# A change to a kernel

A Trainium2 kernel in raw Bass. Each change is traced through the code before it is run; then its result is given, and at the end why.

## The inputs

From the reference program:

~~~python
kernel_name = 'mk_flamingo_gated_d4_seqx_r8_5f686c'
~~~

The reference program's inputs, by name, type and shape:

~~~text
x: float32 [8, 128, 512]
ctx_4096: float32 [8, 128, 512]
mask_BxSxS2_bk0: bool [8, 128, 128]
g_xattn: float32 [4]
g_ffn: float32 [4]
L0_xattn_position_bias: float32 [32, 128, 128]
L0_xattn_ln_weight: float32 [512]
L0_xattn_w_q: float32 [4096, 512]
L0_xattn_w_k: float32 [4096, 512]
L0_xattn_w_v: float32 [4096, 512]
L0_xattn_w_out: float32 [512, 4096]
L0_ffn_W_base: float32 [512, 512]
L0_ffn_b_base: float32 [512]
L0_ffn_W_router: float32 [8, 512]
L0_ffn_A_stack: float32 [8, 16, 512]
L0_ffn_B_stack: float32 [8, 512, 16]
L1_xattn_Wq: float32 [1536, 512]
L1_xattn_Wk: float32 [384, 512]
L1_xattn_Wv: float32 [384, 512]
L1_xattn_Wo: float32 [512, 1536]
L1_ffn_W_base: float32 [512, 512]
L1_ffn_b_base: float32 [512]
L1_ffn_W_gate: float32 [8, 512]
L1_ffn_A: float32 [8, 16, 512]
L1_ffn_B: float32 [8, 512, 16]
L2_xattn_Wq: float32 [512, 512]
L2_xattn_bq: float32 [512]
L2_xattn_Wk: float32 [512, 512]
L2_xattn_bk: float32 [512]
L2_ffn_weight_q: int32 [512, 512]
L2_ffn_scale: float32 [512, 8]
L2_ffn_zp: float32 [512, 8]
L2_ffn_bias: float32 [512]
L3_xattn_Wq: float32 [512, 512]
L3_xattn_bq: float32 [512]
L3_xattn_Wk: float32 [512, 128]
L3_xattn_bk: float32 [128]
L3_xattn_Wv: float32 [512, 128]
L3_xattn_bv: float32 [128]
L3_xattn_Wo: float32 [512, 512]
L3_xattn_bo: float32 [512]
L3_ffn_w_gate: float32 [256, 512]
L3_ffn_s_wgate: float32 [256]
L3_ffn_w_up: float32 [256, 512]
L3_ffn_s_wup: float32 [256]
L3_ffn_w_down: float32 [512, 256]
L3_ffn_s_wdown: float32 [512]
L3_ffn_inv_gate: float32 [512]
L3_ffn_inv_up: float32 [512]
L3_ffn_inv_inter: float32 [256]
~~~

## The kernel

This version passes the check below. Parts that the changes do not touch are left out, as marked.

~~~python
from contextlib import ExitStack
import concourse.bass as bass
from concourse import mybir
F32 = mybir.dt.float32
F32R = mybir.dt.float32r
BF16 = mybir.dt.bfloat16
U8 = mybir.dt.uint8
U32 = mybir.dt.uint32
I32 = mybir.dt.int32
ALU = mybir.AluOpType
ACT = mybir.ActivationFunctionType
AX_X = mybir.AxisListType.X
P = 128
NB = 8
D = 512
DC = D // P
NPAIR = NB // 2
PT2 = 2 * P
EPS = 1e-5
BIG = 1e30
SUM_FLOOR = 1e-30
H0 = 32
NHP = H0 // 2
NE, RANK = 8, 16
H1, KV1, HD1 = 16, 4, 96
G1 = H1 // KV1
NCH = 3
BLK = P - HD1
# ... lines 29 to 33 left out
QMAX = 127.0
ROUND = 12582912.0
SWIGLU_LIMIT = 10.0
NGROUP = 64
L0F, L1X, L1F, L2X, L2F, L3X, L3F = range(1, 8)
UNITS = 12
PASSES = ((0, 0), (0, 1), (1, 0))
def build(nc, A, out):
    with ExitStack() as ctx:
        sems = {}
        def S(name):
            if name not in sems:
                sems[name] = ctx.enter_context(nc.semaphore(name))
            return sems[name]
        def sb(stack, name, shape, dt=F32):
            return stack.enter_context(nc.sbuf_tensor(name, shape, dt))
        banks2 = [ctx.enter_context(nc.psum_tensor(f"banks{k}", [P, 2, 512], F32)) for k in range(4)]
        def bank(n):
            return banks2[n // 2][:, n % 2, :]
        x_res = sb(ctx, "x_res", [P, NB, D])
        ident = sb(ctx, "ident", [P, P])
# ... lines 55 to 64 left out
        cT = [sb(ctx_a, f"cT{l}", [P, DC, NB * P], F32R) for l in range(2)]
# ... lines 66 to 90 left out
        ctx_b = ExitStack()
        ctx_f = ExitStack()
        ffn = {}
        for f in ("f0", "f1"):
            ffn[f] = dict(ra=sb(ctx_f, f + "ra", [P, DC, NE + NE * RANK]), base=sb(ctx_f, f + "base", [P, DC, D]),
                          up=sb(ctx_f, f + "up", [P, D]))
        ctx_f.close()
        xh = sb(ctx_b, "xh", [P, 2, D], BF16)
        xs = sb(ctx_b, "xs", [P, 2, 2, D])
# ... lines 100 to 103 left out
        tb = {k: sb(ctx_b, "tb_" + k, [P, D]) for k in ("f0", "f1", "f2", "x3")}
        xn = sb(ctx_b, "xn", [P, 2, D])
        xnT = sb(ctx_b, "xnT", [P, DC, PT2])
        xb = sb(ctx_b, "xb", [P, 2, D])
        cTp = sb(ctx_b, "cTp", [P, DC, PT2])
        lg = sb(ctx_b, "lg", [P, 2, NE])
        m8 = sb(ctx_b, "m8", [P, 2, 8])
# ... lines 111 to 115 left out
        hs = sb(ctx_b, "hs", [P, 2, P])
        hsT = sb(ctx_b, "hsT", [P, 2, P])
# ... lines 118 to 120 left out
        ctx_1 = ExitStack()
        ctx_x = ExitStack()
        x_raw = sb(ctx_x, "x_raw", [P, NB, D])
        ctx_x.close()
        wq1 = sb(ctx_1, "wq1", [P, DC, H1 * HD1])
        wk1 = sb(ctx_1, "wk1", [P, DC, KV1 * HD1])
        wv1 = sb(ctx_1, "wv1", [P, DC, KV1 * HD1])
        wo1 = sb(ctx_1, "wo1", [P, NCH * KV1, D])
        q1 = sb(ctx_1, "q1", [HD1, H1, PT2])
        at1 = sb(ctx_1, "at1", [P, NCH * KV1, PT2])
        k1 = sb(ctx_1, "k1", [HD1, KV1, 2, 2 * P])
        v1 = sb(ctx_1, "v1", [P, 2, 2, KV1 * HD1])
# ... lines 133 to 147 left out
        sgu3 = sb(ctx_2, "sgu3", [P, 2, I3])
        sd3 = sb(ctx_2, "sd3", [P, D])
        ctx_p = ExitStack()
        wq2 = sb(ctx_p, "wq2", [P, DC, D])
        wk2 = sb(ctx_p, "wk2", [P, DC, D])
        bq2 = sb(ctx_p, "bq2", [P, DC])
        bk2 = sb(ctx_p, "bk2", [P, DC])
        w2q = sb(ctx_p, "w2q", [P, DC, D], I32)
        w2 = sb(ctx_p, "w2", [P, DC, D])
        sc2 = sb(ctx_p, "sc2", [P, DC, D])
        zp2 = sb(ctx_p, "zp2", [P, DC, D])
        ctk = sb(ctx_p, "ctk", [P, 2, D])
        q2 = sb(ctx_p, "q2", [P, DC, PT2])
        k2 = sb(ctx_p, "k2", [P, DC, PT2])
        p2 = sb(ctx_p, "p2", [P, 2, P])
        pT2 = sb(ctx_p, "pT2", [P, 2, P])
        ctx_p.close()
        ctx_p = ExitStack()
# ... lines 166 to 191 left out
        def row(ap):
            return ap.rearrange("(a n) -> a n", a=1).to_broadcast([P, ap.shape[0]])
        def pairs(eng, body):
            with eng.Fori(0, NPAIR - 1) as i:
                body(i)
            body(NPAIR - 1)
        def pairs_ahead(eng, body):
            with eng.Fori(0, NPAIR - 1) as i:
                body(i, False)
            body(NPAIR - 1, True)
        block = ctx.enter_context(nc.Block())
        @block.sync
        def _(sp):
            def load_w(m, n):
# ... lines 206 to 246 left out
            def load_ctx(i):
                sp.dma_start(cTp[:], A["ctxT"][:, :, bass.ds(i * PT2, PT2)]).then_inc(S("cT_ld"), 16)
# ... lines 249 to 254 left out
            load_ctx(0)
            sp.dma_start(tb["x3"][:], row(A["b_x3"])).then_inc(S("tb3_ld"), 16)
            sp.wait_ge(S("res"), NB)
            for t, n in ((wk1, "wk1"), (wv1, "wv1"), (wq1, "wq1"), (wo1, "wo1")):
                sp.dma_start(t[:], A[n]).then_inc(S("x1_ld"), 16)
            def next_ctx(n, i):
                sp.wait_ge(S("cT_used"), n)
                load_ctx(i)
            with sp.Fori(1, NPAIR) as i:
                next_ctx(i, i)
            sp.wait_ge(S("res"), NB * (L1X + 1))
            next_ctx(NPAIR, 0)
            for t, n in ((wq2, "wq2"), (wk2, "wk2"), (bq2, "bq2"), (bk2, "bk2")):
                sp.dma_start(t[:], A[n]).then_inc(S("x2_ld"), 16)
            sp.dma_start(ctk[:], A["ctx"][0:2].rearrange("b s d -> s b d")).then_inc(S("ctk_ld"), 16)
            sp.dma_start(w2q[:], A["w2q"]).then_inc(S("f2_ld"), 16)
            for c in range(DC):
                for h in range(2):
# ... lines 273 to 297 left out
        def _(pool):
# ... lines 299 to 327 left out
            def rsqrt(n):
                pool.wait_ge(S("var_ready"), n + 1)
                pool.tensor_tensor(rstd[:, 0:2], ve[:, 0:2], neg_half[:, 0:2], ALU.pow).then_inc(S("rstd_ready"), 1)
            def add_bias(L, i, t):
                for j in range(2):
                    pool.wait_ge(S("res"), NB * L + 2 * i + j - 1)
                    pool.tensor_tensor(xb[:, j, :], x_res[:, 2 * i + j, :], t[:], ALU.add).then_inc(S("xb_ready"), 1)
            rsqrt(0)
            pool.wait_ge(S("tb_ready"), 1)
            def ffn_pool(L, t):
                def body(i):
                    add_bias(L, i, t)
                    rsqrt(NPAIR * (L - 1) + i + 1)
                pairs(pool, body)
            def plain_pool(L):
                pairs(pool, lambda i: rsqrt(NPAIR * (L - 1) + i + 1))
            ffn_pool(L0F, tb["f0"])
            plain_pool(L1X)
            ffn_pool(L1F, tb["f1"])
            plain_pool(L2X)
            pool.wait_ge(S("res"), NB * (L2X + 1))
            pool.memset(kmask[:], 1.0)
            pool.memset(vbd[:], 0.0)
# ... lines 351 to 353 left out
            pool.drain()
            pool.affine_select(out=kmask[:], in_=kmask[:], compare_op=ALU.is_ge, fill=0.0, base=HD3 - 1,
                               pattern=[[HD3, 2], [2 * HD3, KV3 // 2]], channel_multiplier=-1).then_inc(S("kmask_ready"), 1)
            ffn_pool(L2F, tb["f2"])
            def f3_rsqrt(n):
                pool.wait_ge(S("f3_var"), n + 1)
                pool.tensor_tensor(rstd[:, 2:4], ve[:, 2:4], neg_half[:, 2:4], ALU.pow).then_inc(S("f3_rstd"), 1)
# ... lines 361 to 393 left out
        def _(act):
# ... lines 395 to 486 left out
            def store_xnT(L, i):
                for j in range(2):
                    act.wait_ge(S("tr"), NB * (L - 1) + 2 * i + j + 1)
                    act.activation(xnT[:, :, j * P:(j + 1) * P], bank(j).rearrange("p (c t) -> p c t", c=DC), ACT.Copy)\
                       .then_inc(S("xnT_ready"), 1)
            def store_next(L, i, last):
                store_xnT(L + 1 if last else L, 0 if last else i + 1)
            def ffn_act(L, f):
                def body(i, last):
                    for j in range(2):
                        act.wait_ge(S(f + "_top"), 2 * i + j + 1)
                        act.activation(e2[:, j, :], m8[:, j, 0:1], ACT.Exp, bias=m8[:, j, 1:2], scale=-1.0)\
                           .then_inc(S(f + "_e2"), 1)
                    for j in range(2):
                        act.wait_ge(S(f + "_hst"), 2 * i + j + 1)
                        act.activation(hsT[:, j, :], bank(2 + j)[:, 256:256 + P], ACT.Copy).then_inc(S(f + "_hsT"), 1)
                    store_next(L, i, last)
                pairs_ahead(act, body)
            def x1_act(i, last):
                for c in range(NCH):
                    act.wait_ge(S("k1_mm"), NCH * i + c + 1)
# ... lines 508 to 511 left out
                def queries(kv):
                    for c0, c1 in ((0, 2), (2, 3)):
                        act.wait_ge(S("q1_mm"), 8 * i + 2 * kv + c0 // 2 + 1)
                        src = bank(6 + c0 // 2).rearrange("p (c t) -> p c t", c=2)
                        act.activation(q1[:, G1 * kv + c0:G1 * kv + c1, :], src[0:HD1, 0:c1 - c0], ACT.Copy,
                                       scale=float(HD1) ** -0.5)
                        for c in range(c0, c1):
                            e = act.activation(q1[c * BLK:(c + 1) * BLK, G1 * kv + G1 - 1, :], src[HD1:P, c - c0], ACT.Copy,
                                               scale=float(HD1) ** -0.5)
                        e.then_inc(S("q1_ready"), 1)
                def probs(kv, b):
# ... lines 523 to 528 left out
                def probsT(kv, b):
                    act.wait_ge(S("x1_tp"), 2 * (8 * i + 2 * kv + b) + 1)
                    act.activation(pT1[:, 0, :], bank(0), ACT.Copy).then_inc(S("x1_pT0"), 1)
# ... lines 532 to 538 left out
                    probsT(kv, 1)
                store_next(L1X, i, last)
            def x2_act(i, last):
                for c in range(DC):
                    if c % 2 == 0:
                        act.wait_ge(S("q2_mm"), 2 * i + c // 2 + 1)
                    e = act.activation(q2[:, c, :], bank(2 + c // 2)[:, (c % 2) * PT2:(c % 2 + 1) * PT2], ACT.Identity,
                                       bias=bq2[:, c:c + 1], scale=float(D) ** -0.5)
# ... lines 547 to 572 left out
                def probsT(u):
                    for h in range(2):
                        act.wait_ge(S("x3_tp"), 2 * (U3 * i + u) + h + 1)
                        act.activation(pT3[:, u % 2, 4 * h:4 * h + 4, :], bank(h).rearrange("p (h t) -> p h t", h=4), ACT.Copy)\
                           .then_inc(S("x3_pT"), 1)
# ... lines 578 to 601 left out
                    act.activation(iT[:, j], bank(j)[:, 0:I3].rearrange("p (c t) -> p c t", c=IC3), ACT.Copy,
                                   bias=-ROUND).then_inc(S("f3_iT"), 1)
            store_xnT(L0F, 0)
            ffn_act(L0F, "f0")
            pairs_ahead(act, x1_act)
            ffn_act(L1F, "f1")
            act.wait_ge(S("bias_scaled"), 1)
            pairs_ahead(act, x2_act)
            pairs_ahead(act, lambda i, last: store_next(L2F, i, last))
# ... lines 611 to 620 left out
        def _(pe):
# ... lines 622 to 676 left out
                def turn(g):
                    pe.wait_ge(S("p_ready"), 4 * p + g + 1)
                    for t in range(4):
                        mm = pe.transpose(bank(4)[:, t * P:(t + 1) * P], sA[:, g % 2, t, :], ident[:])
                    mm.then_inc(S("tp"), 1)
# ... lines 682 to 758 left out
            def turn_half(L, i, j):
                pe.wait_ge(S("xn_ready"), NB * (L - 1) + 2 * i + j + 1)
                for c in range(DC):
                    mm = pe.transpose(bank(j)[:, c * P:(c + 1) * P], xn[:, j, c * P:(c + 1) * P], ident[:])
                mm.then_inc(S("tr"), 1)
            def turn_xn(L, i):
                for j in range(2):
                    turn_half(L, i, j)
            def turn_next(L, i, last):
                turn_xn(L + 1 if last else L, 0 if last else i + 1)
            def wait_xnT(L, i, j):
                pe.wait_ge(S("xnT_ready"), NB * (L - 1) + 2 * i + j + 1)
            def ffn_pe(L, f):
                w = ffn[f]
                def body(i, last):
                    for j in range(2):
                        wait_xnT(L, i, j)
                        for c in range(DC):
                            mm = pe.matmul(bank(2 + j)[:, 0:NE + P], xnT[:, c, j * P:(j + 1) * P], w["ra"][:, c, :],
                                           start=c == 0, stop=c == DC - 1)
                        mm.then_inc(S(f + "_ra"), 1)
                    for j in range(2):
                        pe.wait_ge(S("res"), NB * L + 2 * i + j - 1)
                        for c in range(DC):
                            pe.matmul(bank(4 + j), xnT[:, c, j * P:(j + 1) * P], w["base"][:, c, :],
                                      start=c == 0, stop=False)
                    for j in range(2):
                        pe.wait_ge(S(f + "_hs"), 2 * i + j + 1)
                        pe.transpose(bank(2 + j)[:, 256:256 + P], hs[:, j, :], ident[:]).then_inc(S(f + "_hst"), 1)
                    turn_next(L, i, last)
                    for j in range(2):
                        pe.wait_ge(S(f + "_hsT"), 2 * i + j + 1)
                        pe.matmul(bank(4 + j), hsT[:, j, :], w["up"][:], start=False, stop=True).then_inc(S(f + "_out"), 1)
                pe.wait_ge(S(f + "_ld"), 64)
                pairs_ahead(pe, body)
            def x1_pe(i, last):
# ... lines 795 to 805 left out
                def queries(kv, c0, c1):
                    for k in range(c0, c1):
                        n = (NCH * kv + k) * P
                        for c in range(DC):
                            mm = pe.matmul(bank(6 + k // 2)[:, (k % 2) * PT2:(k % 2 + 1) * PT2], wq1[:, c, n:n + P],
                                           xnT[:, c, :], start=c == 0, stop=c == DC - 1)
                        if k > 0:
                            mm.then_inc(S("q1_mm"), 1)
                pe.wait_ge(S("res"), NB * L1X + 2 * i)
                queries(0, 0, NCH)
                for b in range(2):
                    for s, t in enumerate((cTp, xnT)):
                        if 2 * b + s < NCH:
# ... lines 819 to 824 left out
                def scores(kv, b):
                    for h in range(G1):
                        mm = pe.matmul(bank(2 + 2 * b + h // 2)[:, (h % 2) * PT2:(h % 2 + 1) * PT2],
                                       q1[:, G1 * kv + h, b * P:(b + 1) * P], k1[:, kv, b, :], start=True, stop=True)
                    mm.then_inc(S("x1_s"), 1)
                def turn(kv, b):
                    n = 8 * i + 2 * kv + b
# ... lines 832 to 870 left out
                turn_next(L1X, i, last)
                pe.wait_ge(S("x1_at"), 8 * i + 8)
                project(1, 0, NCH * KV1)
            def x2_product(i, w, t, b0, done):
                for oc in range(DC):
                    for c in range(DC):
                        mm = pe.matmul(bank(b0 + oc // 2)[:, (oc % 2) * PT2:(oc % 2 + 1) * PT2],
                                       w[:, c, oc * P:(oc + 1) * P], t[:, c, :], start=c == 0, stop=c == DC - 1)
                    if oc % 2 == 1:
                        mm.then_inc(S(done), 1)
            def x2_keys(i):
                pe.wait_ge(S("cT_ld"), 16 * (NPAIR + i + 1))
                x2_product(i, wk2, cTp, 4, "k2_mm")
                pe.drain().then_inc(S("cT_used"), 1)
            def x2_pe(i, last):
                wait_xnT(L2X, i, 1)
                x2_product(i, wq2, xnT, 2, "q2_mm")
                pe.wait_ge(S("q2_ready"), 2 * i + 2)
                pe.wait_ge(S("k2_ready"), 4 * i + 4)
                pe.wait_ge(S("res"), NB * L2X + 2 * i)
                for j in range(2):
                    for c in range(DC):
# ... lines 893 to 902 left out
                for j in range(2):
                    pe.wait_ge(S("x2_pT"), 2 * i + j + 1)
                    pe.matmul(bank(6 + j), pT2[:, j, :], ctk[:, j, :], start=True, stop=True).then_inc(S("x2_out"), 1)
            def f2_pe(i, last):
                for j in range(2):
                    wait_xnT(L2F, i, j)
                    pe.wait_ge(S("res"), NB * L2F + 2 * i + j - 1)
                    for c in range(DC):
                        mm = pe.matmul(bank(4 + j), xnT[:, c, j * P:(j + 1) * P], w2[:, c, :], start=c == 0, stop=c == DC - 1)
                    mm.then_inc(S("f2_out"), 1)
                    turn_half(L3X if last else L2F, 0 if last else i + 1, j)
            def x3_keys_values(i):
# ... lines 915 to 1007 left out
                    mm.then_inc(S("f3_out"), 1)
            turn_xn(L0F, 0)
            ffn_pe(L0F, "f0")
            pe.wait_ge(S("x1_ld"), 64)
            pairs_ahead(pe, x1_pe)
            ffn_pe(L1F, "f1")
            pe.wait_ge(S("x2_ld"), 64)
            pe.wait_ge(S("res"), NB * L2X)
            x2_keys(0)
            pairs_ahead(pe, x2_pe)
            pe.wait_ge(S("w2_ready"), 1)
            pairs_ahead(pe, f2_pe)
            pe.wait_ge(S("x3_ld"), 7 * 16)
            pe.wait_ge(S("res"), NB * L3X)
            x3_keys_values(0)
            x3_pe(0, True, False)
# ... lines 1024 to 1037 left out
        def _(dve):
# ... lines 1039 to 1120 left out
                def rest(g):
                    dve.wait_ge(S("at_hi"), 4 * p + g + 1)
                    at = slice((g % 2) * 512, (g % 2 + 1) * 512)
                    dve.tensor_tensor(atT[1][:, g // 2, at], bank(5), atT[0][:, g // 2, at].bitcast(F32), ALU.subtract)\
                       .then_inc(S("at_lo"), 1)
# ... lines 1126 to 1189 left out
            def next_stats(i):
                ln_stats(2 * i + 2 if not isinstance(i, int) else (2 * i + 2) % NB)
            def next_apply(L, i):
                ln_apply(NPAIR * (L - 1) + i + 1, 2 * i + 2 if not isinstance(i, int) else (2 * i + 2) % NB)
            def update(i, j, src, gate, add):
                dve.scalar_tensor_tensor(out=x_res[:, 2 * i + j, :], in0=src, scalar=gates[:, gate:gate + 1], in1=add,
                                         op0=ALU.mult, op1=ALU.add).then_inc(S("res"), 1)
            def ffn_dve(L, f, gate, scaling):
                def body(i):
                    next_stats(i)
                    for j in range(2):
                        dve.wait_ge(S(f + "_ra"), 2 * i + j + 1)
                        dve.tensor_copy(lg[:, j, :], bank(2 + j)[:, 0:NE])
                    dve.drain()
                    for j in range(2):
                        dve.max(m8[:, j, :], lg[:, j, :]).then_inc(S(f + "_top"), 1)
                    dve.drain()
                    for j in range(2):
                        dve.max_index(i8[:, j, :], m8[:, j, :], lg[:, j, :])
                    dve.drain()
                    dve.tensor_copy(idxf[:], i8[:, :, 0:2])
                    dve.wait_ge(S(f + "_e2"), 2 * i + 2)
                    dve.tensor_scalar(tw[:, :, 2:3], e2[:], 1.0, None, ALU.add)
                    dve.drain()
                    dve.reciprocal(tw[:, :, 0:1], tw[:, :, 2:3])
                    dve.drain()
                    dve.tensor_tensor(tw[:, :, 1:2], tw[:, :, 0:1], e2[:], ALU.mult)
                    dve.drain()
                    for j in range(2):
                        for k in range(2):
                            dve.tensor_scalar(oh[:, j, k, :], iota8[:], idxf[:, j, k:k + 1], tw[:, j, k:k + 1],
                                              ALU.is_equal, ALU.mult)
                    dve.drain()
                    dve.tensor_tensor(oh[:, :, 2, :], oh[:, :, 0, :], oh[:, :, 1, :], ALU.add)
                    dve.drain()
                    for j in range(2):
                        dve.scalar_tensor_tensor(out=hs[:, j, :].rearrange("p (e r) -> p e r", e=NE),
                                                 in0=bank(2 + j)[:, NE:NE + P].rearrange("p (e r) -> p e r", e=NE),
                                                 scalar=scaling, in1=oh[:, j, 2, :].unsqueeze(2).to_broadcast([P, NE, RANK]),
                                                 op0=ALU.mult, op1=ALU.mult).then_inc(S(f + "_hs"), 1)
                    next_apply(L, i)
                    for j in range(2):
                        dve.wait_ge(S(f + "_out"), 2 * i + j + 1)
                        dve.wait_ge(S("xb_ready"), (0 if f == "f0" else NB) + 2 * i + j + 1)
                        update(i, j, bank(4 + j), gate, xb[:, j, :])
                pairs(dve, body)
            def recip_scale(k, n):
                dve.reciprocal(rs[:, k, 0:n], sm[:, k, 0:n])
                return dve.drain()
            def x1_dve(i):
                next_stats(i)
                for b in range(2):
                    for s in range(2):
                        dve.wait_ge(S("v1_mm"), 4 * i + 2 * b + s + 1)
                        dve.tensor_copy(v1[:, b, s, :], bank(2 + 2 * b + s)[:, 0:KV1 * HD1]).then_inc(S("v1_ready"), 1)
                def row_max(kv, b):
                    dve.wait_ge(S("x1_s"), 8 * i + 2 * kv + b + 1)
                    dve.tensor_reduce(nm[:, b, 0:G1], banks2[1 + b][:].rearrange("p a (h k) -> p (a h) k", h=2), AX_X, ALU.max,
                                      negate=True).then_inc(S("x1_max"), 1)
                def norm(kv, b):
                    dve.wait_ge(S("x1_e"), 8 * i + 2 * kv + b + 1)
                    recip_scale(b, G1)
                    for h in range(G1):
                        e = dve.tensor_scalar(p1[:, b, h, :], p1[:, b, h, :], rs[:, b, h:h + 1], None, ALU.mult)
                    e.then_inc(S("x1_p"), 1)
                def attended(kv, b):
                    n = 8 * i + 2 * kv + b
                    dve.wait_ge(S("x1_tp"), 2 * n + 2)
                    dve.tensor_copy(pT1[:, 1, :], bank(1)).then_inc(S("x1_pT1"), 1)
                    dve.wait_ge(S("x1_pv"), n + 1)
                    src, t = bank(2 + 2 * b).rearrange("p (h t) -> p h t", h=G1), slice(b * P, (b + 1) * P)
                    dve.tensor_copy(at1[0:HD1, NCH * kv:NCH * kv + NCH, t], src[0:HD1, 0:NCH])
                    for c in range(NCH):
                        e = dve.tensor_copy(at1[HD1:P, NCH * kv + c, t], src[c * BLK:(c + 1) * BLK, G1 - 1])
                    e.then_inc(S("x1_at"), 1)
                for kv in range(KV1):
                    row_max(kv, 0)
                    row_max(kv, 1)
                    norm(kv, 0)
                    norm(kv, 1)
                    attended(kv, 0)
                    if kv == KV1 - 1:
                        next_apply(L1X, i)
                    attended(kv, 1)
                for j in range(2):
                    dve.wait_ge(S("x1_out"), 2 * i + j + 1)
                    update(i, j, bank(6 + j), 1, x_res[:, 2 * i + j, :])
            def x2_keys(i):
                for c in range(DC):
                    if c % 2 == 0:
                        dve.wait_ge(S("k2_mm"), 2 * i + c // 2 + 1)
                    dve.tensor_scalar(k2[:, c, :], bank(4 + c // 2)[:, (c % 2) * PT2:(c % 2 + 1) * PT2], bk2[:, c:c + 1], None,
                                      ALU.add).then_inc(S("k2_ready"), 1)
            def x2_dve(i, last):
# ... lines 1284 to 1288 left out
                for j in range(2):
                    dve.wait_ge(S("x2_e"), 2 * i + j + 1)
                    recip_scale(j, 1)
                    dve.tensor_scalar(p2[:, j, :], p2[:, j, :], rs[:, j, 0:1], None, ALU.mult).then_inc(S("x2_p"), 1)
                if not last:
                    x2_keys(i + 1)
                for j in range(2):
                    dve.wait_ge(S("x2_out"), 2 * i + j + 1)
                    update(i, j, bank(6 + j), 2, x_res[:, 2 * i + j, :])
            def f2_dve(i):
                next_stats(i)
                next_apply(L2F, i)
                for j in range(2):
                    dve.wait_ge(S("f2_out"), 2 * i + j + 1)
                    dve.wait_ge(S("xb_ready"), 2 * NB + 2 * i + j + 1)
                    update(i, j, bank(4 + j), 6, xb[:, j, :])
            def scales(dst, inv, amax):
                dve.drain()
                dve.tensor_scalar(dst, amax, 1.0 / QMAX, 1e-8, ALU.mult, ALU.max)
                dve.drain()
                dve.reciprocal(inv, dst)
                dve.drain()
# ... lines 1311 to 1440 left out
                    dve.wait_ge(S("f3_out"), 2 * i + j + 1)
                    dve.scalar_tensor_tensor(out=yd[:, j, :], in0=bank(6 + j), scalar=isc[:, i, j:j + 1], in1=sd3[:],
                                             op0=ALU.mult, op1=ALU.mult).then_inc(S("f3_yd"), 1)
            ffn_dve(L0F, "f0", 4, 2.0)
            pairs(dve, x1_dve)
            ffn_dve(L1F, "f1", 5, 1.0)
            dve.wait_ge(S("x2_ld"), 64)
            dve.tensor_scalar(bq2[:], bq2[:], float(D) ** -0.5, None, ALU.mult).then_inc(S("bias_scaled"), 1)
            dve.wait_ge(S("f2_ld"), 16 * (1 + 4 * DC))
            for c in range(DC):
                dve.tensor_tensor(w2[:, c, :], w2q[:, c, :], zp2[:, c, :], ALU.subtract)
            dve.drain()
            for c in range(DC):
                dve.tensor_tensor(w2[:, c, :], w2[:, c, :], sc2[:, c, :], ALU.mult)
            dve.drain().then_inc(S("w2_ready"), 1)
            x2_keys(0)
            pairs_ahead(dve, x2_dve)
            pairs(dve, f2_dve)
            dve.wait_ge(S("x3_ld"), 7 * 16)
            dve.wait_ge(S("tb3_ld"), 16)
            dve.tensor_scalar(tb["x3"][:], tb["x3"][:], gates[:, 3:4], None, ALU.mult).then_inc(S("tb_ready"), 1)
# ... lines 1462 to 1492 left out
def kernel(**inputs):
# ... lines 1494 to 1496 left out
    I = {k: np.asarray(v) for k, v in inputs.items()}
# ... lines 1498 to 1537 left out
    for name, a in arrays.items():
        a = np.ascontiguousarray(a)
        sent[f"in_{name}"] = a
        aps[name] = nc.dram_tensor(f"in_{name}", a.shape, mybir.dt.from_np(a.dtype), kind="ExternalInput").ap()
    out = nc.dram_tensor("out_x", (NB, P, D), F32, kind="ExternalOutput").ap()
# ... lines 1543 to 1546 left out
~~~

## The check

Each version is built for the chip and then run in the instruction-level simulator with its race detector on. The run must end, and the outputs must be finite and agree with the reference within bounds. A version can fail by a data race, a semaphore race, a deadlock, NaN or inf, wrong values, a read of memory that it has not written, or a refusal by the build. The simulator fills memory that was never written with NaN and refuses most reads of bytes that still belong to an earlier tile.

## Change 1, to the kernel above

~~~diff
--- before.py
+++ after.py
@@ -36,6 +36,8 @@
 SWIGLU_LIMIT = 10.0
 NGROUP = 64
 L0F, L1X, L1F, L2X, L2F, L3X, L3F = range(1, 8)
+WHOLE = {L0F: 0, L1X: 1, L1F: 2, L3X: 3}
+PARTS = {L1X: 0, L2X: 1, L2F: 2}
 UNITS = 12
 PASSES = ((0, 0), (0, 1), (1, 0))
 def build(nc, A, out):
@@ -91,9 +93,13 @@
         ctx_b = ExitStack()
         ctx_f = ExitStack()
         ffn = {}
+        ctx_g = ExitStack()
+        f0base = sb(ctx_g, "f0base", [P, DC, D])
+        ctx_g.close()
+        xnTp = [sb(ctx_f, f"xnT_part{l}", [P, DC, PT2], F32R) for l in range(2)]
         for f in ("f0", "f1"):
-            ffn[f] = dict(ra=sb(ctx_f, f + "ra", [P, DC, NE + NE * RANK]), base=sb(ctx_f, f + "base", [P, DC, D]),
-                          up=sb(ctx_f, f + "up", [P, D]))
+            ffn[f] = dict(ra=sb(ctx_f, f + "ra", [P, DC, NE + NE * RANK]),
+                          base=f0base if f == "f0" else sb(ctx_f, f + "base", [P, DC, D]), up=sb(ctx_f, f + "up", [P, D]))
         ctx_f.close()
         xh = sb(ctx_b, "xh", [P, 2, D], BF16)
         xs = sb(ctx_b, "xs", [P, 2, 2, D])
@@ -122,11 +128,14 @@
         ctx_x = ExitStack()
         x_raw = sb(ctx_x, "x_raw", [P, NB, D])
         ctx_x.close()
-        wq1 = sb(ctx_1, "wq1", [P, DC, H1 * HD1])
+        wq1 = [sb(ctx_1, f"wq1_{l}", [P, DC, H1 * HD1], F32R) for l in range(2)]
         wk1 = sb(ctx_1, "wk1", [P, DC, KV1 * HD1])
         wv1 = sb(ctx_1, "wv1", [P, DC, KV1 * HD1])
         wo1 = sb(ctx_1, "wo1", [P, NCH * KV1, D])
-        q1 = sb(ctx_1, "q1", [HD1, H1, PT2])
+        ctx_x = ExitStack()
+        wq1_raw = sb(ctx_x, "wq1_raw", [P, DC, H1 * HD1])
+        ctx_x.close()
+        q1 = sb(ctx_1, "q1", [HD1, 2, G1, PT2])
         at1 = sb(ctx_1, "at1", [P, NCH * KV1, PT2])
         k1 = sb(ctx_1, "k1", [HD1, KV1, 2, 2 * P])
         v1 = sb(ctx_1, "v1", [P, 2, 2, KV1 * HD1])
@@ -148,14 +157,18 @@
         sgu3 = sb(ctx_2, "sgu3", [P, 2, I3])
         sd3 = sb(ctx_2, "sd3", [P, D])
         ctx_p = ExitStack()
-        wq2 = sb(ctx_p, "wq2", [P, DC, D])
-        wk2 = sb(ctx_p, "wk2", [P, DC, D])
+        wk2 = [sb(ctx_p, f"wk2_{l}", [P, DC, D], F32R) for l in range(2)]
+        wq2 = [sb(ctx_p, f"wq2_{l}", [P, DC, D], F32R) for l in range(2)]
         bq2 = sb(ctx_p, "bq2", [P, DC])
         bk2 = sb(ctx_p, "bk2", [P, DC])
         w2q = sb(ctx_p, "w2q", [P, DC, D], I32)
-        w2 = sb(ctx_p, "w2", [P, DC, D])
         sc2 = sb(ctx_p, "sc2", [P, DC, D])
         zp2 = sb(ctx_p, "zp2", [P, DC, D])
+        ctx_x = ExitStack()
+        raw2 = {m: sb(ctx_x, f"w{m}2_raw", [P, DC, D]) for m in "kq"}
+        ctx_x.close()
+        w2 = [sb(ctx_p, f"w2_{l}", [P, DC, D], F32R) for l in range(2)]
+        cTpp = [sb(ctx_p, f"cT_part{l}", [P, DC, PT2], F32R) for l in range(2)]
         ctk = sb(ctx_p, "ctk", [P, 2, D])
         q2 = sb(ctx_p, "q2", [P, DC, PT2])
         k2 = sb(ctx_p, "k2", [P, DC, PT2])
@@ -199,6 +212,13 @@
             with eng.Fori(0, NPAIR - 1) as i:
                 body(i, False)
             body(NPAIR - 1, True)
+        def pairs_split(eng, body, late, end):
+            with eng.Fori(0, NPAIR - 2) as i:
+                body(i, False)
+            body(NPAIR - 2, False)
+            late()
+            body(NPAIR - 1, True)
+            end()
         block = ctx.enter_context(nc.Block())
         @block.sync
         def _(sp):
@@ -255,8 +275,10 @@
             load_ctx(0)
             sp.dma_start(tb["x3"][:], row(A["b_x3"])).then_inc(S("tb3_ld"), 16)
             sp.wait_ge(S("res"), NB)
-            for t, n in ((wk1, "wk1"), (wv1, "wv1"), (wq1, "wq1"), (wo1, "wo1")):
+            sp.dma_start(wq1_raw[:], A["wq1"]).then_inc(S("wq1_ld"), 16)
+            for t, n in ((wk1, "wk1"), (wv1, "wv1")):
                 sp.dma_start(t[:], A[n]).then_inc(S("x1_ld"), 16)
+            sp.dma_start(wo1[:], A["wo1"]).then_inc(S("wo1_ld"), 16)
             def next_ctx(n, i):
                 sp.wait_ge(S("cT_used"), n)
                 load_ctx(i)
@@ -264,7 +286,9 @@
                 next_ctx(i, i)
             sp.wait_ge(S("res"), NB * (L1X + 1))
             next_ctx(NPAIR, 0)
-            for t, n in ((wq2, "wq2"), (wk2, "wk2"), (bq2, "bq2"), (bk2, "bk2")):
+            for m in "kq":
+                sp.dma_start(raw2[m][:], A[f"w{m}2"]).then_inc(S(f"w{m}2_ld"), 16)
+            for t, n in ((bq2, "bq2"), (bk2, "bk2")):
                 sp.dma_start(t[:], A[n]).then_inc(S("x2_ld"), 16)
             sp.dma_start(ctk[:], A["ctx"][0:2].rearrange("b s d -> s b d")).then_inc(S("ctk_ld"), 16)
             sp.dma_start(w2q[:], A["w2q"]).then_inc(S("f2_ld"), 16)
@@ -335,16 +359,32 @@
             rsqrt(0)
             pool.wait_ge(S("tb_ready"), 1)
             def ffn_pool(L, t):
-                def body(i):
+                def body(i, last):
                     add_bias(L, i, t)
                     rsqrt(NPAIR * (L - 1) + i + 1)
-                pairs(pool, body)
-            def plain_pool(L):
-                pairs(pool, lambda i: rsqrt(NPAIR * (L - 1) + i + 1))
-            ffn_pool(L0F, tb["f0"])
-            plain_pool(L1X)
-            ffn_pool(L1F, tb["f1"])
-            plain_pool(L2X)
+                return body
+            def rest(parts, raw, name, n=1, c0=0, c1=DC):
+                pool.wait_ge(S(name + "_hi"), n)
+                for c in range(c0, c1):
+                    e = pool.tensor_tensor(parts[1][:, c, :], raw[:, c, :], parts[0][:, c, :].bitcast(F32), ALU.subtract)
+                if c1 == DC:
+                    e.then_inc(S(name + "_lo"), 1)
+            def context_rest(i):
+                rest(cTpp, cTp, "cT", i + 1)
+                pool.drain().then_inc(S("cT_used"), 1)
+            pairs_split(pool, ffn_pool(L0F, tb["f0"]), lambda: rest(wq1, wq1_raw, "wq1", 1, 0, 2),
+                        lambda: rest(wq1, wq1_raw, "wq1", 1, 2, DC))
+            pairs(pool, lambda i: rsqrt(NPAIR * (L1X - 1) + i + 1))
+            def x2_late():
+                rest(wk2, raw2["k"], "wk2")
+                context_rest(0)
+            pairs_split(pool, ffn_pool(L1F, tb["f1"]), x2_late, lambda: rest(wq2, raw2["q"], "wq2"))
+            def x2_pool(i, last):
+                rsqrt(NPAIR * (L2X - 1) + i + 1)
+                if not last:
+                    context_rest(i + 1)
+            pairs_ahead(pool, x2_pool)
+            rest(w2, zp2, "w2")
             pool.wait_ge(S("res"), NB * (L2X + 1))
             pool.memset(kmask[:], 1.0)
             pool.memset(vbd[:], 0.0)
@@ -354,7 +394,7 @@
             pool.drain()
             pool.affine_select(out=kmask[:], in_=kmask[:], compare_op=ALU.is_ge, fill=0.0, base=HD3 - 1,
                                pattern=[[HD3, 2], [2 * HD3, KV3 // 2]], channel_multiplier=-1).then_inc(S("kmask_ready"), 1)
-            ffn_pool(L2F, tb["f2"])
+            pairs_ahead(pool, ffn_pool(L2F, tb["f2"]))
             def f3_rsqrt(n):
                 pool.wait_ge(S("f3_var"), n + 1)
                 pool.tensor_tensor(rstd[:, 2:4], ve[:, 2:4], neg_half[:, 2:4], ALU.pow).then_inc(S("f3_rstd"), 1)
@@ -487,21 +527,30 @@
             def store_xnT(L, i):
                 for j in range(2):
                     act.wait_ge(S("tr"), NB * (L - 1) + 2 * i + j + 1)
-                    act.activation(xnT[:, :, j * P:(j + 1) * P], bank(j).rearrange("p (c t) -> p c t", c=DC), ACT.Copy)\
-                       .then_inc(S("xnT_ready"), 1)
+                    src, t = bank(j).rearrange("p (c t) -> p c t", c=DC), slice(j * P, (j + 1) * P)
+                    if L in WHOLE:
+                        act.activation(xnT[:, :, t], src, ACT.Copy).then_inc(S("xnT_ready"), 1)
+                    if L in PARTS:
+                        act.activation(xnTp[0][:, :, t], src, ACT.Copy).then_inc(S("xnT_hi"), 1)
+            def high(part, raw, name):
+                act.activation(part[:], raw, ACT.Copy).then_inc(S(name + "_hi"), 1)
+            def context_high(i):
+                act.wait_ge(S("cT_ld"), 16 * (NPAIR + i + 1))
+                high(cTpp[0], cTp[:], "cT")
             def store_next(L, i, last):
                 store_xnT(L + 1 if last else L, 0 if last else i + 1)
-            def ffn_act(L, f):
+            def ffn_act(L):
+                second = int(L == L1F)
                 def body(i, last):
                     for j in range(2):
-                        act.wait_ge(S(f + "_top"), 2 * i + j + 1)
+                        act.wait_ge(S("ffn_top"), NB * second + 2 * i + j + 1)
                         act.activation(e2[:, j, :], m8[:, j, 0:1], ACT.Exp, bias=m8[:, j, 1:2], scale=-1.0)\
-                           .then_inc(S(f + "_e2"), 1)
+                           .then_inc(S("ffn_e2"), 1)
                     for j in range(2):
-                        act.wait_ge(S(f + "_hst"), 2 * i + j + 1)
-                        act.activation(hsT[:, j, :], bank(2 + j)[:, 256:256 + P], ACT.Copy).then_inc(S(f + "_hsT"), 1)
+                        act.wait_ge(S("ffn_hst"), NB * second + 2 * i + j + 1)
+                        act.activation(hsT[:, j, :], bank(2 + j)[:, 256:256 + P], ACT.Copy).then_inc(S("ffn_hsT"), 1)
                     store_next(L, i, last)
-                pairs_ahead(act, body)
+                return body
             def x1_act(i, last):
                 for c in range(NCH):
                     act.wait_ge(S("k1_mm"), NCH * i + c + 1)
@@ -513,10 +562,10 @@
                     for c0, c1 in ((0, 2), (2, 3)):
                         act.wait_ge(S("q1_mm"), 8 * i + 2 * kv + c0 // 2 + 1)
                         src = bank(6 + c0 // 2).rearrange("p (c t) -> p c t", c=2)
-                        act.activation(q1[:, G1 * kv + c0:G1 * kv + c1, :], src[0:HD1, 0:c1 - c0], ACT.Copy,
+                        act.activation(q1[:, kv % 2, c0:c1, :], src[0:HD1, 0:c1 - c0], ACT.Copy,
                                        scale=float(HD1) ** -0.5)
                         for c in range(c0, c1):
-                            e = act.activation(q1[c * BLK:(c + 1) * BLK, G1 * kv + G1 - 1, :], src[HD1:P, c - c0], ACT.Copy,
+                            e = act.activation(q1[c * BLK:(c + 1) * BLK, kv % 2, G1 - 1, :], src[HD1:P, c - c0], ACT.Copy,
                                                scale=float(HD1) ** -0.5)
                         e.then_inc(S("q1_ready"), 1)
                 def probs(kv, b):
@@ -539,6 +588,13 @@
                     probsT(kv, 1)
                 store_next(L1X, i, last)
             def x2_act(i, last):
+                if last:
+                    act.wait_ge(S("w2_ready"), 1)
+                    act.wait_ge(S("wq2_lo"), 1)
+                    high(w2[0], zp2[:], "w2")
+                else:
+                    act.wait_ge(S("k2_mm"), 2 * i + 2)
+                    context_high(i + 1)
                 for c in range(DC):
                     if c % 2 == 0:
                         act.wait_ge(S("q2_mm"), 2 * i + c // 2 + 1)
@@ -602,9 +658,17 @@
                     act.activation(iT[:, j], bank(j)[:, 0:I3].rearrange("p (c t) -> p c t", c=IC3), ACT.Copy,
                                    bias=-ROUND).then_inc(S("f3_iT"), 1)
             store_xnT(L0F, 0)
-            ffn_act(L0F, "f0")
+            def x1_late():
+                act.wait_ge(S("wq1_ld"), 16)
+                high(wq1[0], wq1_raw[:], "wq1")
+            pairs_split(act, ffn_act(L0F), x1_late, lambda: None)
             pairs_ahead(act, x1_act)
-            ffn_act(L1F, "f1")
+            def x2_late():
+                for m, w in (("k", wk2), ("q", wq2)):
+                    act.wait_ge(S(f"w{m}2_ld"), 16)
+                    high(w[0], raw2[m][:], f"w{m}2")
+                context_high(0)
+            pairs_split(act, ffn_act(L1F), x2_late, lambda: None)
             act.wait_ge(S("bias_scaled"), 1)
             pairs_ahead(act, x2_act)
             pairs_ahead(act, lambda i, last: store_next(L2F, i, last))
@@ -767,28 +831,37 @@
             def turn_next(L, i, last):
                 turn_xn(L + 1 if last else L, 0 if last else i + 1)
             def wait_xnT(L, i, j):
-                pe.wait_ge(S("xnT_ready"), NB * (L - 1) + 2 * i + j + 1)
+                pe.wait_ge(S("xnT_ready"), NB * WHOLE[L] + 2 * i + j + 1)
+            def wait_parts(L, i, j):
+                pe.wait_ge(S("xnT_lo"), NB * PARTS[L] + 2 * i + j + 1)
+            def split_product(dst, w, x):
+                n = 0
+                for c in range(DC):
+                    for l, r in PASSES:
+                        mm = pe.matmul(dst, w(l, c), x(r, c), start=n == 0, stop=n == 3 * DC - 1)
+                        n += 1
+                return mm
             def ffn_pe(L, f):
-                w = ffn[f]
+                w, second = ffn[f], int(L == L1F)
                 def body(i, last):
                     for j in range(2):
                         wait_xnT(L, i, j)
                         for c in range(DC):
                             mm = pe.matmul(bank(2 + j)[:, 0:NE + P], xnT[:, c, j * P:(j + 1) * P], w["ra"][:, c, :],
                                            start=c == 0, stop=c == DC - 1)
-                        mm.then_inc(S(f + "_ra"), 1)
+                        mm.then_inc(S("ffn_ra"), 1)
                     for j in range(2):
                         pe.wait_ge(S("res"), NB * L + 2 * i + j - 1)
                         for c in range(DC):
                             pe.matmul(bank(4 + j), xnT[:, c, j * P:(j + 1) * P], w["base"][:, c, :],
                                       start=c == 0, stop=False)
                     for j in range(2):
-                        pe.wait_ge(S(f + "_hs"), 2 * i + j + 1)
-                        pe.transpose(bank(2 + j)[:, 256:256 + P], hs[:, j, :], ident[:]).then_inc(S(f + "_hst"), 1)
+                        pe.wait_ge(S("ffn_hs"), NB * second + 2 * i + j + 1)
+                        pe.transpose(bank(2 + j)[:, 256:256 + P], hs[:, j, :], ident[:]).then_inc(S("ffn_hst"), 1)
                     turn_next(L, i, last)
                     for j in range(2):
-                        pe.wait_ge(S(f + "_hsT"), 2 * i + j + 1)
-                        pe.matmul(bank(4 + j), hsT[:, j, :], w["up"][:], start=False, stop=True).then_inc(S(f + "_out"), 1)
+                        pe.wait_ge(S("ffn_hsT"), NB * second + 2 * i + j + 1)
+                        pe.matmul(bank(4 + j), hsT[:, j, :], w["up"][:], start=False, stop=True).then_inc(S("ffn_out"), 1)
                 pe.wait_ge(S(f + "_ld"), 64)
                 pairs_ahead(pe, body)
             def x1_pe(i, last):
@@ -806,12 +879,12 @@
                 def queries(kv, c0, c1):
                     for k in range(c0, c1):
                         n = (NCH * kv + k) * P
-                        for c in range(DC):
-                            mm = pe.matmul(bank(6 + k // 2)[:, (k % 2) * PT2:(k % 2 + 1) * PT2], wq1[:, c, n:n + P],
-                                           xnT[:, c, :], start=c == 0, stop=c == DC - 1)
+                        mm = split_product(bank(6 + k // 2)[:, (k % 2) * PT2:(k % 2 + 1) * PT2],
+                                           lambda l, c: wq1[l][:, c, n:n + P], lambda r, c: xnTp[r][:, c, :])
                         if k > 0:
                             mm.then_inc(S("q1_mm"), 1)
                 pe.wait_ge(S("res"), NB * L1X + 2 * i)
+                wait_parts(L1X, i, 1)
                 queries(0, 0, NCH)
                 for b in range(2):
                     for s, t in enumerate((cTp, xnT)):
@@ -825,7 +898,7 @@
                 def scores(kv, b):
                     for h in range(G1):
                         mm = pe.matmul(bank(2 + 2 * b + h // 2)[:, (h % 2) * PT2:(h % 2 + 1) * PT2],
-                                       q1[:, G1 * kv + h, b * P:(b + 1) * P], k1[:, kv, b, :], start=True, stop=True)
+                                       q1[:, kv % 2, h, b * P:(b + 1) * P], k1[:, kv, b, :], start=True, stop=True)
                     mm.then_inc(S("x1_s"), 1)
                 def turn(kv, b):
                     n = 8 * i + 2 * kv + b
@@ -871,20 +944,18 @@
                 turn_next(L1X, i, last)
                 pe.wait_ge(S("x1_at"), 8 * i + 8)
                 project(1, 0, NCH * KV1)
-            def x2_product(i, w, t, b0, done):
+            def x2_product(w, t, b0, done):
                 for oc in range(DC):
-                    for c in range(DC):
-                        mm = pe.matmul(bank(b0 + oc // 2)[:, (oc % 2) * PT2:(oc % 2 + 1) * PT2],
-                                       w[:, c, oc * P:(oc + 1) * P], t[:, c, :], start=c == 0, stop=c == DC - 1)
+                    mm = split_product(bank(b0 + oc // 2)[:, (oc % 2) * PT2:(oc % 2 + 1) * PT2],
+                                       lambda l, c: w[l][:, c, oc * P:(oc + 1) * P], lambda r, c: t[r][:, c, :])
                     if oc % 2 == 1:
                         mm.then_inc(S(done), 1)
             def x2_keys(i):
-                pe.wait_ge(S("cT_ld"), 16 * (NPAIR + i + 1))
-                x2_product(i, wk2, cTp, 4, "k2_mm")
-                pe.drain().then_inc(S("cT_used"), 1)
+                pe.wait_ge(S("cT_lo"), i + 1)
+                x2_product(wk2, cTpp, 4, "k2_mm")
             def x2_pe(i, last):
-                wait_xnT(L2X, i, 1)
-                x2_product(i, wq2, xnT, 2, "q2_mm")
+                wait_parts(L2X, i, 1)
+                x2_product(wq2, xnTp, 2, "q2_mm")
                 pe.wait_ge(S("q2_ready"), 2 * i + 2)
                 pe.wait_ge(S("k2_ready"), 4 * i + 4)
                 pe.wait_ge(S("res"), NB * L2X + 2 * i)
@@ -905,10 +976,9 @@
                     pe.matmul(bank(6 + j), pT2[:, j, :], ctk[:, j, :], start=True, stop=True).then_inc(S("x2_out"), 1)
             def f2_pe(i, last):
                 for j in range(2):
-                    wait_xnT(L2F, i, j)
+                    wait_parts(L2F, i, j)
                     pe.wait_ge(S("res"), NB * L2F + 2 * i + j - 1)
-                    for c in range(DC):
-                        mm = pe.matmul(bank(4 + j), xnT[:, c, j * P:(j + 1) * P], w2[:, c, :], start=c == 0, stop=c == DC - 1)
+                    mm = split_product(bank(4 + j), lambda l, c: xnTp[l][:, c, j * P:(j + 1) * P], lambda r, c: w2[r][:, c, :])
                     mm.then_inc(S("f2_out"), 1)
                     turn_half(L3X if last else L2F, 0 if last else i + 1, j)
             def x3_keys_values(i):
@@ -1008,14 +1078,17 @@
                     mm.then_inc(S("f3_out"), 1)
             turn_xn(L0F, 0)
             ffn_pe(L0F, "f0")
-            pe.wait_ge(S("x1_ld"), 64)
+            pe.wait_ge(S("x1_ld"), 32)
+            pe.wait_ge(S("wo1_ld"), 16)
+            pe.wait_ge(S("wq1_lo"), 1)
             pairs_ahead(pe, x1_pe)
             ffn_pe(L1F, "f1")
-            pe.wait_ge(S("x2_ld"), 64)
+            pe.wait_ge(S("wk2_lo"), 1)
             pe.wait_ge(S("res"), NB * L2X)
             x2_keys(0)
+            pe.wait_ge(S("wq2_lo"), 1)
             pairs_ahead(pe, x2_pe)
-            pe.wait_ge(S("w2_ready"), 1)
+            pe.wait_ge(S("w2_lo"), 1)
             pairs_ahead(pe, f2_pe)
             pe.wait_ge(S("x3_ld"), 7 * 16)
             pe.wait_ge(S("res"), NB * L3X)
@@ -1191,24 +1264,34 @@
                 ln_stats(2 * i + 2 if not isinstance(i, int) else (2 * i + 2) % NB)
             def next_apply(L, i):
                 ln_apply(NPAIR * (L - 1) + i + 1, 2 * i + 2 if not isinstance(i, int) else (2 * i + 2) % NB)
+            def part_lo(L, i, j):
+                if L in PARTS:
+                    dve.wait_ge(S("xnT_hi"), NB * PARTS[L] + 2 * i + j + 1)
+                    t = slice(j * P, (j + 1) * P)
+                    dve.tensor_tensor(xnTp[1][:, :, t], bank(j).rearrange("p (c t) -> p c t", c=DC),
+                                      xnTp[0][:, :, t].bitcast(F32), ALU.subtract).then_inc(S("xnT_lo"), 1)
+            def next_lo(L, i, last):
+                for j in range(2):
+                    part_lo(L + 1 if last else L, 0 if last else i + 1, j)
             def update(i, j, src, gate, add):
                 dve.scalar_tensor_tensor(out=x_res[:, 2 * i + j, :], in0=src, scalar=gates[:, gate:gate + 1], in1=add,
                                          op0=ALU.mult, op1=ALU.add).then_inc(S("res"), 1)
-            def ffn_dve(L, f, gate, scaling):
-                def body(i):
+            def ffn_dve(L, gate, scaling):
+                second = int(L == L1F)
+                def body(i, last):
                     next_stats(i)
                     for j in range(2):
-                        dve.wait_ge(S(f + "_ra"), 2 * i + j + 1)
+                        dve.wait_ge(S("ffn_ra"), NB * second + 2 * i + j + 1)
                         dve.tensor_copy(lg[:, j, :], bank(2 + j)[:, 0:NE])
                     dve.drain()
                     for j in range(2):
-                        dve.max(m8[:, j, :], lg[:, j, :]).then_inc(S(f + "_top"), 1)
+                        dve.max(m8[:, j, :], lg[:, j, :]).then_inc(S("ffn_top"), 1)
                     dve.drain()
                     for j in range(2):
                         dve.max_index(i8[:, j, :], m8[:, j, :], lg[:, j, :])
                     dve.drain()
                     dve.tensor_copy(idxf[:], i8[:, :, 0:2])
-                    dve.wait_ge(S(f + "_e2"), 2 * i + 2)
+                    dve.wait_ge(S("ffn_e2"), NB * second + 2 * i + 2)
                     dve.tensor_scalar(tw[:, :, 2:3], e2[:], 1.0, None, ALU.add)
                     dve.drain()
                     dve.reciprocal(tw[:, :, 0:1], tw[:, :, 2:3])
@@ -1226,17 +1309,18 @@
                         dve.scalar_tensor_tensor(out=hs[:, j, :].rearrange("p (e r) -> p e r", e=NE),
                                                  in0=bank(2 + j)[:, NE:NE + P].rearrange("p (e r) -> p e r", e=NE),
                                                  scalar=scaling, in1=oh[:, j, 2, :].unsqueeze(2).to_broadcast([P, NE, RANK]),
-                                                 op0=ALU.mult, op1=ALU.mult).then_inc(S(f + "_hs"), 1)
+                                                 op0=ALU.mult, op1=ALU.mult).then_inc(S("ffn_hs"), 1)
                     next_apply(L, i)
+                    next_lo(L, i, last)
                     for j in range(2):
-                        dve.wait_ge(S(f + "_out"), 2 * i + j + 1)
-                        dve.wait_ge(S("xb_ready"), (0 if f == "f0" else NB) + 2 * i + j + 1)
+                        dve.wait_ge(S("ffn_out"), NB * second + 2 * i + j + 1)
+                        dve.wait_ge(S("xb_ready"), NB * second + 2 * i + j + 1)
                         update(i, j, bank(4 + j), gate, xb[:, j, :])
-                pairs(dve, body)
+                pairs_ahead(dve, body)
             def recip_scale(k, n):
                 dve.reciprocal(rs[:, k, 0:n], sm[:, k, 0:n])
                 return dve.drain()
-            def x1_dve(i):
+            def x1_dve(i, last):
                 next_stats(i)
                 for b in range(2):
                     for s in range(2):
@@ -1274,6 +1358,8 @@
                 for j in range(2):
                     dve.wait_ge(S("x1_out"), 2 * i + j + 1)
                     update(i, j, bank(6 + j), 1, x_res[:, 2 * i + j, :])
+                    if j == 0:
+                        next_lo(L1X, i, last)
             def x2_keys(i):
                 for c in range(DC):
                     if c % 2 == 0:
@@ -1290,18 +1376,21 @@
                     dve.wait_ge(S("x2_e"), 2 * i + j + 1)
                     recip_scale(j, 1)
                     dve.tensor_scalar(p2[:, j, :], p2[:, j, :], rs[:, j, 0:1], None, ALU.mult).then_inc(S("x2_p"), 1)
+                next_lo(L2X, i, last)
                 if not last:
                     x2_keys(i + 1)
                 for j in range(2):
                     dve.wait_ge(S("x2_out"), 2 * i + j + 1)
                     update(i, j, bank(6 + j), 2, x_res[:, 2 * i + j, :])
-            def f2_dve(i):
+            def f2_dve(i, last):
                 next_stats(i)
                 next_apply(L2F, i)
                 for j in range(2):
                     dve.wait_ge(S("f2_out"), 2 * i + j + 1)
                     dve.wait_ge(S("xb_ready"), 2 * NB + 2 * i + j + 1)
                     update(i, j, bank(4 + j), 6, xb[:, j, :])
+                    if not last:
+                        part_lo(L2F, i + 1, j)
             def scales(dst, inv, amax):
                 dve.drain()
                 dve.tensor_scalar(dst, amax, 1.0 / QMAX, 1e-8, ALU.mult, ALU.max)
@@ -1441,21 +1530,21 @@
                     dve.wait_ge(S("f3_out"), 2 * i + j + 1)
                     dve.scalar_tensor_tensor(out=yd[:, j, :], in0=bank(6 + j), scalar=isc[:, i, j:j + 1], in1=sd3[:],
                                              op0=ALU.mult, op1=ALU.mult).then_inc(S("f3_yd"), 1)
-            ffn_dve(L0F, "f0", 4, 2.0)
-            pairs(dve, x1_dve)
-            ffn_dve(L1F, "f1", 5, 1.0)
-            dve.wait_ge(S("x2_ld"), 64)
+            ffn_dve(L0F, 4, 2.0)
+            pairs_ahead(dve, x1_dve)
+            ffn_dve(L1F, 5, 1.0)
+            dve.wait_ge(S("x2_ld"), 32)
             dve.tensor_scalar(bq2[:], bq2[:], float(D) ** -0.5, None, ALU.mult).then_inc(S("bias_scaled"), 1)
             dve.wait_ge(S("f2_ld"), 16 * (1 + 4 * DC))
             for c in range(DC):
-                dve.tensor_tensor(w2[:, c, :], w2q[:, c, :], zp2[:, c, :], ALU.subtract)
+                dve.tensor_tensor(zp2[:, c, :], w2q[:, c, :], zp2[:, c, :], ALU.subtract)
             dve.drain()
             for c in range(DC):
-                dve.tensor_tensor(w2[:, c, :], w2[:, c, :], sc2[:, c, :], ALU.mult)
+                dve.tensor_tensor(zp2[:, c, :], zp2[:, c, :], sc2[:, c, :], ALU.mult)
             dve.drain().then_inc(S("w2_ready"), 1)
             x2_keys(0)
             pairs_ahead(dve, x2_dve)
-            pairs(dve, f2_dve)
+            pairs_ahead(dve, f2_dve)
             dve.wait_ge(S("x3_ld"), 7 * 16)
             dve.wait_ge(S("tb3_ld"), 16)
             dve.tensor_scalar(tb["x3"][:], tb["x3"][:], gates[:, 3:4], None, ALU.mult).then_inc(S("tb_ready"), 1)
~~~

### Trace

1. Hunks in order.
- Tables `WHOLE` and `PARTS` index `xnT_ready`, `xnT_hi` and `xnT_lo` counts.
- `f0base` goes in a closed stack; `xnTp` (two F32R [P,4,256]) takes its place under the ffn tiles.
- `wq1` becomes two F32R parts; `wq1_raw` overlays `q1`/`at1`/`k1`; `q1` shrinks to two slots.
- `wk2`, `wq2`, `w2` become part pairs; `raw2` overlays `w2`; `cTpp` is new.
- `pairs_split` is added. SP loads raw weights under `wq1_ld`, `wo1_ld`, `wk2_ld`, `wq2_ld`.
- Pool makes low parts (`rest`, `context_rest`) and now gives the L2X `cT_used` increments.
- ACT makes high parts; the f0/f1 semaphores merge into `ffn_*`.
- PE uses `split_product` in x1 queries, x2 and f2. DVE gains `part_lo`/`next_lo` and dequantises into `zp2`.

2. The ffn overlay. `f0base` is 4*512*4 = 8192 bytes at the stack base; the two `xnTp` are 4096 each, the same 8192. The rest is 2176+2048+2176+8192+2048 = 16640, total 24832, as before (2*12416). So the ffn tiles end where they did before. Can `xnTp[0]` be written while PE still reads `f0base`? The first write is `store_xnT(L1X, 0)`, behind `act.wait_ge(S("tr"), ...)`. In the last L0F body the PE issues the base matmuls before `turn_next`, and the Trainium skill's TensorE page has matmuls complete in program order. The low part waits `xnT_hi`. Ordered.

3. Space in x1. Printed tiles: `x_res` 16384 and `ident` 512; ctx_b at least 24832+8192+4*4096+2048+128 = 51584; ctx_1 is 49152+6144+6144+24576+8192+12288+8192+6144 = 120832, with `p1` and `pT1` about 12288 more. That is near 201600 against about 208 KiB usable under the SBUF page. The unseen tiles prevent a full sum, but the margin is about 11 KB. `wq1_raw` (24576) fits over `q1`+`at1`+`k1` (28672).

4. `wq1`. ACT waits `wq1_ld` 16, writes `wq1[0]` and increments `wq1_hi`. Pool does chunks 0-1 in `late`, 2-3 in `end`, and increments `wq1_lo` only when `c1 == DC`. PE waits `wq1_lo` 1 before `x1_pe`. `q1`, `k1` and `at1` over the raw bytes are first written after matmuls that follow this wait, so neither ACT nor Pool is still reading raw. `x1_ld` 32 covers `wk1` and `wv1`; `wo1_ld` 16 covers the third. The names agree.

5. Counts. `xnT_ready` is incremented for L0F (1-8), L1X (9-16), L1F (17-24), L3X (25 on); `NB * WHOLE[L]` gives 0, 8, 16, 24. `xnT_hi` and `xnT_lo` run L1X 1-8, L2X 9-16, L2F 17-24 against `PARTS` 0, 1, 2. L1F pair 0 in `ffn_*` waits for 9 and 10 with `second` = 1; pair 3 for 15 and 16. The `e2` wait is 8+2i+2. These agree.

6. Banks 0 and 1 gain a DVE read after ACT's. Can PE rewrite bank(j) first, or ACT and DVE collide? DVE waits `xnT_hi`, incremented by ACT's last read of that bank. In x1, PE waits `wait_parts(L1X, i, 1)` before `queries(0, 0, NCH)` and all later probability transposes into banks 0 and 1. The key products before that are partly left out; the v1 loop covers banks 2-5 and guards its first three (`2 * b + s < NCH`), which suggests keys in 2-4, but that line is unseen. In x2, `wait_parts(L2X, i, 1)` opens the body. In f2, bank(j) is turned after `wait_parts(L2F, i, j)`. Closed on the printed lines.

7. Reuse of `xnTp`. ACT's write for pair i+1 waits `tr`, issued after PE's wait on `xnT_lo` of pair i and after its f2 product for that j. DVE's read of the old high part is finished by then. In f2 the j slices are handled separately, in matching order.

8. Progress in x1 DVE. `next_lo(L1X, i, last)` sits after update j=0. It needs `xnT_hi`, hence `tr` from `turn_next`, placed before `wait_ge(x1_at, 8*i+8)` and project(1). `xn_ready` came from `next_apply`, before `attended(kv, 1)`. No cycle. For the last trip the target is L1F, not in PARTS, so nothing is waited. In f2 `if not last` does the same for L3X.

9. Two-slot `q1`. ACT writes slot kv%2 after the `q1_mm` of kv. Does that follow `scores(kv-2)`? The loop body is partly left out; in any order where at most one query group runs ahead, PE order gives it. No contradicting line is printed.

10. Context parts. Trip 0: SP loads after `cT_used` 4, so `cT_ld` reaches 80 = 16*(4+1). ACT writes `cTpp[0]`, `cT_hi` 1; Pool writes `cTpp[1]`, `cT_lo` 1, `drain().then_inc(cT_used)` 5. Two engines increment `cT_used`, but Pool's first increment depends through `cT_ld` on PE's fourth, so a wait is not met ambiguously. In `x2_act(i)` ACT waits `k2_mm` 2i+2 before overwriting, so PE has finished with both parts and Pool had finished before `cT_lo`. At i=2 it makes context 3; at i=3 it makes `w2` instead. Four releases in total, as before.

11. Could that early wait in `x2_act` hang? Context i+1 needs SP's load, which needs `cT_used` from `context_rest(i)`, already past. Pool's next `context_rest` comes after `rsqrt`, which needs only DVE statistics. `next_lo(L2X, ...)` in DVE follows the `x2_p` increments that PE's transposes need, and `x2_keys(i+1)` on PE needs nothing from DVE after it. The middle of `x2_pe` is left out; the printed edges form no cycle.

12. `raw2` and `w2`: both 16384 at one offset. `w2[0]` is written only after `wq2_lo`; Pool's `wk2` rest precedes it in queue, and Pool had waited for `wq2_hi`, which follows ACT's own raw reads. `w2[1]` follows `w2_hi`. `zp2` holds the dequantised weight after `w2_ready`. PE waits `w2_lo`. Ordered.

13. `w2` now lies about 57344-73728 within `ctx_p`, formerly 24576-32768. The following `ctx_p` holds x3 tiles, and Pool's memsets of `kmask` and `vbd` start at `res` 40, while L2F still reads `w2`. Do they overlap? Their allocation lines are left out, as is the SP load order. Not decidable here, and it remains the largest unseen exposure.

14. Operands. `part_lo` has one PSUM and one SBUF input; Pool touches only SBUF; matmul operands are both F32R. Each split group starts at n=0 and stops at 11, and groups sharing a bank run one after another, so the `has_written` clearing in the PSUM page does no harm. The dropped low×low pass is the precision already implied by `PASSES`.

15. Weighing: no printed line yields a certain fault. The riskiest new access is DVE's second read of bank(j), closed by `wait_parts` before PE reuses it; next is the relocated `w2` against unseen x3 tiles. The forecast is a pass, with doubt left for that overlay and the space total.

Verdict before the run: it passes the check (chance of passing: 69 in 100).

### Result

The version passed the check.

## Why change 1 passed

A near version failed with a data race:

~~~text
RaceCondition: Single-core race (core 0)
WRITE(cT_part0) without proper synchronization with prior op READ(cT_part0) which is PE instruction #6199, but this WRITE is only synchronized with PE instructions through #6184.
Prior Instruction I-4546 :  PE Matmult out=[dt.float32@banks2_set+256:[[1024, 128], [1, 256]]] in=[dt.float32r@cT_part0_set:[[1024, 128], [1, 256]], dt.float32r@wk2_1_set+128:[[2048, 128], [1, 128]]] start_tensor_calc=False stop_tensor_calc=False tile_size=(128, 128) tile_position=(0, 0) 
[cut]
~~~

From that version to this one:

~~~diff
--- before.py
+++ after.py
@@ -594,4 +594,5 @@
                     high(w2[0], zp2[:], "w2")
                 else:
+                    act.wait_ge(S("k2_mm"), 2 * i + 2)
                     context_high(i + 1)
                 for c in range(DC):
~~~

The easiest place to break was the reuse of `cTpp[0]`. The release of the staging buffer moved from PE to Pool: `context_rest` ends with `pool.drain().then_inc(S("cT_used"), 1)`. That shows Pool has finished with `cTp` and its own read of `cTpp[0]`. It says nothing of PE, which now reads the parts. So in the first trip `cT_ld`, the wait inside `context_high`, can be met while `x2_keys(0)` still multiplies.

`act.wait_ge(S("k2_mm"), 2 * i + 2)` closes this. `x2_product` increments `k2_mm` at `oc` 1 and 3, two per context, so 2i+2 marks the last product of context i. Matmuls complete in program order (the Trainium skill, TensorE page). `cTpp[1]` follows, since Pool writes it after `cT_hi`.

The near version lacks only that wait. Its message names a WRITE of `cT_part0` against a PE matmul reading `cT_part0` with `wk2_1` at +128: a key product of `x2_keys`, at `oc` = 1, pass (1, 0). The write was ordered only through PE #6184, the read is #6199. The part of the message shown does not name the writer; by the code it is ACT's `high(cTpp[0], cTp[:], "cT")`, since `cTpp` is new in this change and the diff has no other line that writes its first part.

The deciding rule, from code and message: a buffer may be rewritten by one engine only behind a wait or an explicit drain that covers its last reader on every other engine.

On a chip. No chip run of this version is shown, and a pass in the simulator leaves that open.

The trace in hindsight. The forecast was right. Step 10 decided it: it quotes the wait on `k2_mm` 2i+2 and draws from it that PE has finished with both parts. The last step nevertheless ranked the second read of bank(j) and the moved `w2` as riskier. Step 3's "ctx_b at least" counts 24832 bytes of a stack closed before `xh` is allocated and leaves out the printed `xh` and `xs` (10240 bytes), so that floor rests on left-out lines, as do the sizes of `p1` and `pT1`. Steps 6, 9 and 11 lean on left-out parts of `x1_pe` and `x2_pe`, and step 13 was left open. The pass settles, for the simulator and build, the space total, the key banks, the two `q1` slots and the `w2` overlay.

To carry over. When a change splits a loaded buffer into derived parts and moves its release to the engine that makes the last of them, check that each rewrite of a part waits for the last matmul reading that part, not only for the reload of the source.
